# A change to a kernel

A Trainium2 kernel in Tile for eight cores. Each change is traced through the code before it is run; then its result is given, and at the end why.

## The inputs

From the reference program:

~~~python
kernel_name = 'mk_conv_preact_d2_conv_nchw16_9132c0'
~~~

The reference program's inputs, by name, type and shape, before any split over the cores:

~~~text
x: bfloat16 [4, 16, 256, 256]
L0_conv_conv_w: bfloat16 [400, 16, 3, 3]
L0_conv_conv_b: bfloat16 [400]
L1_conv_base_weight: bfloat16 [16, 16, 9, 9]
L1_conv_spline_weight: bfloat16 [16, 16, 9, 9, 8]
L1_conv_spline_scaler: bfloat16 [16, 16, 9, 9]
L1_conv_bias_weight: bfloat16 [16]
~~~

## The kernel

This version passes the check below.

~~~python
import numpy as np
import concourse.bass as bass
from concourse import mybir
from concourse.kernels.custom_comms.mesh import tile_mesh_allgather_device
BF = mybir.dt.bfloat16
F16 = mybir.dt.float16
F32 = mybir.dt.float32
ALU = mybir.AluOpType
ACT = mybir.ActivationFunctionType
AX = mybir.AxisListType
RING = [0, 1, 2, 3, 5, 6, 7, 8]
U_GROUPS = [
    [(6, 1, 3), (11, 2, 2), (16, 1, 3)],
    [(0, 1, 5), (5, 5, 3)],
    [(20, 1, 5), (9, 5, 3)],
]
PITCH = 260
WROWS = 136
G8 = [list(range(8))]
SCALE = 1.0 / 256.0
PL = 66 * 256
def input_shard_spec():
    return {"x": (("core_a", "core_b"), None, None, None)}
def _tables():
    p = np.arange(128)
    ident = np.eye(128, dtype=np.float32)
    sel = np.zeros((128, 2, 32), np.float32)
    for r in range(2):
        sel[p, r, 16 * r + p % 16] = SCALE
    ca = p // 8
    cj = p % 16
    a1 = (ca[:, None] // 2 == ca[None, :] // 2) / 16.0
    a1j = (ca[:, None] // 2 == cj[None, :] // 2) / 16.0
    a2 = (cj[:, None] // 2 == cj[None, :] // 2) / 16.0
    mats = np.concatenate([a1, a1j, a2], axis=1).astype(np.float32)
    small = np.concatenate([ident, sel.reshape(128, 64)], axis=1)
    tab = np.zeros((8, 128, 40), np.float32)
    hf = p // 64
    f = (p // 16) % 4
    dd = np.array([0, 2, 1, 3])[f]
    z = 1.5 - f
    a = np.abs(np.abs(z) - 2)
    g0 = np.maximum(2 - a, 0) ** 3 - 4 * np.maximum(1 - a, 0) ** 3
    gm0 = g0 * (z >= 0)
    for core in range(8):
        h = core & 1
        t = tab[core]
        for k in range(8):
            t[:, k] = 0.5 if k // 2 == core // 2 else 0.0
        m0 = np.where(hf == 0, float(h == 1), 1.0)
        m1 = np.where(hf == 1, float(h == 0), 1.0)
        t[:, 8], t[:, 9] = m0, m1
        t[:, 10], t[:, 11] = g0 * (1 - m0), g0 * (1 - m1)
        t[:, 12], t[:, 13] = gm0 * (1 - m0), gm0 * (1 - m1)
        t[:, 14] = np.where((hf == 0) & (dd == 0) & (h == 0), 0.0, 1.0)
        t[:, 15] = np.where((hf == 1) & (dd == 3) & (h == 1), 0.0, 1.0)
        t[:, 16] = np.where((p // 16) % 2 == 0, float(h == 1), float(h == 0))
        t[:, 17] = 1.5 - f
        t[:, 18] = (f - 1.5) / 2.5
        t[:, 19], t[:, 20] = g0, gm0
        for s in range(4):
            t[:, 25 + s] = dd == s
    return small, mats, tab
def kernel(tc, ins, outs):
    nc = tc.nc
    x, out = ins["x"], outs[0]
    cw, cb = ins["L0_conv_conv_w"], ins["L0_conv_conv_b"]
    bw, sw = ins["L1_conv_base_weight"], ins["L1_conv_spline_weight"]
    sc, bias = ins["L1_conv_spline_scaler"], ins["L1_conv_bias_weight"]
    small_np, mats_np, tab_np = _tables()
    small_d = nc.inline_tensor(small_np, name="small_tab")
    mats_d = nc.inline_tensor(mats_np, name="mats_tab")
    tab_d = nc.inline_tensor(tab_np, name="core_tab")
    xw = nc.dram_tensor("xw_pad", [16, WROWS, PITCH], BF)
    x1d = nc.dram_tensor("x1_rows", [2, 16, 66, 256], BF)
    wspl_d = nc.dram_tensor("w_spline", [2, 4, 16, 144], F16)
    wbase_d = nc.dram_tensor("w_base", [16, 144], F16)
    mine_d = nc.dram_tensor("mine_rows", [16, 128, 256], BF)
    gath = nc.dram_tensor("gath_rows", [8, 16, 128, 256], BF)
    pid = nc.sync.partition_id()
    h128 = (pid % 2) * 128
    h128a = (nc.scalar.partition_id() % 2) * 128
    ctx = tc.sbuf_pool(name="const", bufs=1)
    const = ctx.__enter__()
    small = const.tile([128, 192], F32, name="small")
    mats = const.tile([128, 384], F32, name="mats")
    tab = const.tile([128, 40], F32, name="tab")
    ident = const.tile([128, 128], BF, name="ident")
    sel = const.tile([128, 2, 32], BF, name="sel")
    bias_p = const.tile([128, 1], F32, name="bias_p")
    bias_b = const.tile([128, 1], BF, name="bias_b")
    w1 = const.tile([128, 384], BF, name="w1")
    w2 = const.tile([128, 128], BF, name="w2")
    xj = const.tile([128, 8, 2, 256], BF, name="xj")
    xc = const.tile([128, 8, 2, 256], BF, name="xc")
    xh = const.tile([32, 256], BF, name="xh")
    xch = const.tile([32, 256], BF, name="xch")
    x1 = const.tile([128, 8, 2, 256], BF, name="x1")
    x1h = const.tile([32, 256], BF, name="x1h")
    st2 = const.tile([128, 8, 6], F32, name="st2")
    wt = const.tile([128, 2, 4, 3, 32], F16, name="wt")
    ws = const.tile([128, 3, 32], F16, name="ws")
    eps1 = const.tile([128, 1], F32, name="eps1")
    warm = const.tile([128, 1], F32, name="warm")
    nc.vector.memset(eps1[:], 1e-5)
    nc.scalar.activation(warm[:], eps1[:], ACT.Sqrt)
    with tc.sbuf_pool(name="init", bufs=1) as ini, tc.psum_pool(name="psi", bufs=1) as psi:
        xa = ini.tile([128, 16, 512], BF, name="xa")
        xs = x[0].rearrange("c (s r) w -> (c s) (r w)", s=8)
        for k in range(4):
            nc.sync.dma_start(xa[:, 4 * k:4 * k + 4, :].rearrange("p a b -> p (a b)"), xs[:, 2048 * k:2048 * (k + 1)])
        xo = ini.tile([128, 16, 256], BF, name="xo")
        own = x[0, :, bass.ds(h128, 128), :]
        nc.sync.dma_start(xo[:], own.rearrange("c (s r) w -> c s r w", s=8))
        hl = ini.tile([32, 4, 256], BF, name="hl")
        nc.sync.dma_start(hl[:], bass.AP(x, 124 * 256, [[1024, 2], [65536, 16], [256, 4], [1, 256]]))
        nc.sync.dma_start(xh[:], bass.AP(x, 127 * 256, [[256, 2], [65536, 16], [1, 256]]))
        nc.sync.dma_start(tab[:], tab_d[bass.ds(pid, 1), :, :].rearrange("a p k -> (a p) k"))
        nc.gpsimd.dma_start(small[:], small_d[:, :])
        nc.gpsimd.dma_start(mats[:], mats_d[:, :])
        nc.gpsimd.tensor_copy(ident[:], small[:, 0:128])
        nc.gpsimd.tensor_copy(sel[:].rearrange("p a b -> p (a b)"), small[:, 128:192])
        wn = ini.tile([128, 3, 144], BF, name="wn")
        wr = ini.tile([128, 144], BF, name="wr")
        bn = ini.tile([128, 3], BF, name="bn")
        br = ini.tile([128, 1], BF, name="br")
        for t in range(3):
            k0 = 0
            for (u0, us, n) in U_GROUPS[t]:
                nc.scalar.dma_start(wn[16 * k0:16 * (k0 + n), t, :], bass.AP(cw, u0 * 144, [[us * 144, n], [3600, 16], [1, 144]]))
                nc.scalar.dma_start(bn[16 * k0:16 * (k0 + n), t:t + 1], bass.AP(cb, u0, [[us, n], [25, 16], [1, 1]]))
                k0 += n
        nc.scalar.dma_start(wr[:], bass.AP(cw, 12 * 144, [[0, 8], [3600, 16], [1, 144]]))
        nc.scalar.dma_start(br[:], bass.AP(cb, 12, [[0, 8], [25, 16], [1, 1]]))
        st = ini.tile([128, 16, 6], F32, name="st")
        for k in range(16):
            nc.vector.bn_stats(st[:, k, :], xa[:, k, :])
        mv = ini.tile([128, 2], F32, name="mv")
        nc.vector.bn_aggr(mv[:], st[:].rearrange("p a b -> p (a b)"))
        me = ini.tile([128, 2], F32, name="me")
        nc.vector.tensor_copy(me[:, 0:1], mv[:, 0:1])
        nc.vector.scalar_tensor_tensor(me[:, 1:2], mv[:, 0:1], mv[:, 0:1], mv[:, 1:2], ALU.mult, ALU.add)
        pm = psi.tile([128, 2, 2], F32, name="pm")
        nc.tensor.matmul(pm[:, 0, :], lhsT=mats[:, 0:128], rhs=me[:], start=True, stop=True)
        nc.tensor.matmul(pm[:, 1, :], lhsT=mats[:, 128:256], rhs=me[:], start=True, stop=True)
        gs = ini.tile([128, 2, 2], F32, name="gs")
        nc.vector.tensor_copy(gs[:], pm[:])
        va = ini.tile([128, 2], F32, name="va")
        nc.vector.tensor_mul(va[:], gs[:, :, 0], gs[:, :, 0])
        nc.vector.tensor_sub(va[:], gs[:, :, 1], va[:])
        sd = ini.tile([128, 2], F32, name="sd")
        nc.scalar.activation(sd[:], va[:], ACT.Sqrt, bias=eps1[:])
        rs = ini.tile([128, 2], F32, name="rs")
        nc.vector.reciprocal(rs[:], sd[:])
        nb = ini.tile([128, 2], F32, name="nb")
        nc.vector.scalar_tensor_tensor(nb[:], gs[:, :, 0], -1.0, rs[:], ALU.mult, ALU.mult)
        xn = ini.tile([128, 16, PITCH], BF, name="xn")
        nc.gpsimd.memset(xn[:, :, 0:2], 0.0)
        nc.gpsimd.memset(xn[:, :, 258:260], 0.0)
        hn = ini.tile([32, 4, PITCH], BF, name="hn")
        nc.gpsimd.memset(hn[:], 0.0)
        nc.vector.tensor_scalar(xn[:, :, 2:258], xo[:], rs[:, 0:1], nb[:, 0:1], ALU.mult, ALU.add)
        nc.sync.dma_start(xw[:, 4:132, :].rearrange("c (s r) w -> c s (r w)", s=8), xn[:].rearrange("p r w -> p (r w)"))
        hs = ini.tile([32, 2], F32, name="hs")
        nc.vector.tensor_mul(hs[:, 0:1], rs[0:32, 1:2], tab[0:32, 16:17])
        nc.vector.tensor_mul(hs[:, 1:2], nb[0:32, 1:2], tab[0:32, 16:17])
        nc.vector.tensor_scalar(hn[:, :, 2:258], hl[:], hs[:, 0:1], hs[:, 1:2], ALU.mult, ALU.add)
        nc.sync.dma_start(bass.AP(xw, 0, [[132 * PITCH, 2], [WROWS * PITCH, 16], [1, 4 * PITCH]]), hn[:].rearrange("p r w -> p (r w)"))
        wd = ini.tile([128, 3, 145], BF, name="wd")
        for t in range(3):
            wv = wn[:, t, :].rearrange("p (c k) -> p k c", k=9)
            rv = wr[:].rearrange("p (c k) -> p k c", k=9)
            dv = wd[:, t, 0:144].rearrange("p (k c) -> p k c", k=9)
            nc.vector.tensor_sub(dv[:, 0:4, :], wv[:, 0:4, :], rv[:, 0:4, :])
            nc.vector.tensor_sub(dv[:, 4:8, :], wv[:, 5:9, :], rv[:, 5:9, :])
            nc.vector.tensor_sub(dv[:, 8:9, :], wv[:, 4:5, :], rv[:, 4:5, :])
            nc.vector.tensor_sub(wd[:, t, 144:145], bn[:, t:t + 1], br[:])
        pw1 = psi.tile([128, 384], F32, name="pw1")
        pw2 = psi.tile([128, 128], F32, name="pw2")
        nc.gpsimd.memset(w2[:], 0.0)
        for t in range(3):
            nc.tensor.matmul(pw1[:, 128 * t:128 * t + 128], lhsT=wd[:, t, 0:128], rhs=ident[:], start=True, stop=True)
        for t in range(3):
            nc.tensor.matmul(pw2[32 * t:32 * t + 17, :], lhsT=wd[:, t, 128:145], rhs=ident[:], start=True, stop=True)
        nc.vector.tensor_copy(w1[:], pw1[:])
        for t in range(3):
            nc.vector.tensor_copy(w2[32 * t:32 * t + 17, :], pw2[32 * t:32 * t + 17, :])
        for j in range(4):
            for r in range(2):
                for q in range(2):
                    src = x[0, :, bass.ds(h128a + (4 * j + 2 * q + r), 113), :]
                    src = bass.AP(src.tensor, src.offset, [[65536, 16], [16 * 256, 8], [1, 256]])
                    nc.scalar.dma_start(xj[32 * j + 16 * r:32 * j + 16 * r + 16, :, q, :], src)
        cs = ini.tile([128, 2], F32, name="cs")
        nc.vector.tensor_scalar(cs[:, 0:1], rs[:, 1:2], SCALE, None, ALU.mult)
        nc.vector.tensor_scalar(cs[:, 1:2], nb[:, 1:2], SCALE, None, ALU.mult)
        nc.vector.tensor_scalar(xch[:], xh[:], cs[0:32, 0:1], cs[0:32, 1:2], ALU.mult, ALU.add)
        nc.vector.tensor_scalar(xc[:].rearrange("p a b c -> p (a b c)"), xj[:].rearrange("p a b c -> p (a b c)"), cs[:, 0:1], cs[:, 1:2], ALU.mult, ALU.add)
        swt = ini.tile([128, 2, 9, 72], BF, name="swt")
        sct = ini.tile([128, 2, 9, 9], BF, name="sct")
        bwt = ini.tile([128, 2, 9, 9], BF, name="bwt")
        for oo in range(2):
            nc.gpsimd.dma_start(swt[:, oo].rearrange("p k n -> p (k n)"), bass.AP(sw, oo * 10368, [[648, 16], [20736, 8], [1, 648]]))
            nc.gpsimd.dma_start(sct[:, oo].rearrange("p k n -> p (k n)"), bass.AP(sc, oo * 1296, [[81, 16], [2592, 8], [1, 81]]))
            nc.gpsimd.dma_start(bwt[:, oo].rearrange("p k n -> p (k n)"), bass.AP(bw, oo * 1296, [[81, 16], [2592, 8], [1, 81]]))
        nc.gpsimd.dma_start(bias_b[:], bass.AP(bias, 0, [[0, 8], [1, 16], [1, 1]]))
        nc.gpsimd.tensor_copy(bias_p[:], bias_b[:])
        prod = ini.tile([128, 18, 9, 8], F32, name="prod")
        nc.gpsimd.tensor_tensor(
            prod[:],
            swt[:].rearrange("p o k (n s) -> p (o k) n s", s=8),
            sct[:].rearrange("p o k n -> p (o k) n").unsqueeze(3).to_broadcast([128, 18, 9, 8]),
            ALU.mult,
        )
        acc = ini.tile([128, 2, 72], F32, name="acc")
        bac = ini.tile([128, 2, 9], F32, name="bac")
        pv = prod[:].rearrange("p (o k) n s -> p o k (n s)", o=2)
        nc.gpsimd.tensor_add(acc[:], pv[:, :, 0, :], pv[:, :, 1, :])
        nc.gpsimd.tensor_add(bac[:], bwt[:, :, 0, :], bwt[:, :, 1, :])
        for k in range(2, 9):
            nc.gpsimd.tensor_add(acc[:], acc[:], pv[:, :, k, :])
            nc.gpsimd.tensor_add(bac[:], bac[:], bwt[:, :, k, :])
        av = acc[:].rearrange("p o (n s) -> p (o n) s", s=8)
        dif = ini.tile([128, 18, 4], F32, name="dif")
        nc.gpsimd.tensor_sub(dif[:], av[:, :, 4:8], av[:, :, 0:4])
        lh = ini.tile([128, 2, 4, 18], F16, name="lh")
        nc.gpsimd.tensor_scalar(lh[:, 0].rearrange("p f m -> p m f"), av[:, :, 0:4], 1.0 / 6.0, None, ALU.mult)
        nc.gpsimd.tensor_scalar(lh[:, 1].rearrange("p f m -> p m f"), dif[:], 1.0 / 6.0, None, ALU.mult)
        bh = ini.tile([128, 18], F16, name="bh")
        nc.gpsimd.tensor_copy(bh[:], bac[:].rearrange("p o n -> p (o n)"))
        nc.gpsimd.dma_start(bass.AP(wspl_d, 0, [[18, 128], [2304, 8], [1, 18]]), lh[:].rearrange("p a f m -> p (a f) m"))
        nc.gpsimd.dma_start(bass.AP(wbase_d, 0, [[18, 128], [1, 18]]), bh[:])
        wv_ = ini.tile([128, 2, 16, 9], F16, name="wv_")
        wb_ = ini.tile([128, 16, 9], F16, name="wb_")
        for hf in range(2):
            nc.gpsimd.dma_start(wv_[64 * hf:64 * hf + 64].rearrange("p a o n -> p a (o n)"), bass.AP(wspl_d, 0, [[144, 64], [9216, 2], [1, 144]]))
        nc.gpsimd.dma_start(wb_[:].rearrange("p o n -> p (o n)"), bass.AP(wbase_d, 0, [[0, 8], [144, 16], [1, 144]]))
        nc.gpsimd.memset(wt[:], 0.0)
        wsf = ini.tile([128, 3, 2, 16], F32, name="wsf")
        mk2 = ini.tile([128, 3, 16], F32, name="mk2")
        for r in range(2):
            for fi in range(2):
                for dy in range(3):
                    nc.gpsimd.tensor_copy(wt[:, fi, r + dy, :, 16 * r:16 * r + 16], wv_[:, fi, :, 3 * dy:3 * dy + 3].rearrange("p o x -> p x o"))
            for dy in range(3):
                d = r + dy
                dst = mk2[:] if dy else wsf[:, :, r, :]
                nc.gpsimd.tensor_scalar(dst, wb_[:, :, 3 * dy:3 * dy + 3].rearrange("p o n -> p n o"), tab[:, 25 + d:26 + d], None, ALU.mult)
                if dy:
                    nc.gpsimd.tensor_add(wsf[:, :, r, :], wsf[:, :, r, :], mk2[:])
        nc.gpsimd.tensor_copy(ws[:].rearrange("p a b -> p (a b)"), wsf[:].rearrange("p a r b -> p (a r b)"))
    tctx = tc.sbuf_pool(name="t23", bufs=1, reuse_waits="tile")
    tp = tctx.__enter__()
    t2 = tp.tile([128, 2, 33, 256], BF, name="t2")
    t3 = tp.tile([128, 32, 256], BF, name="t3")
    def load_t2(hf, par, k0, n):
        q = 64 * hf
        o = (32 * hf + k0) * 256 + (16 * PL if par == 0 else 256)
        nc.sync.dma_start(t2[q:q + 64, par, k0:k0 + n, :].rearrange("p r w -> p (r w)"), bass.AP(x1d, o, [[0, 4], [PL, 16], [1, n * 256]]))
    def load_t3(hf, p0, n):
        for i in range(2):
            q = 64 * hf + 32 * i
            o = (32 * hf + p0) * 256 + (256 if i else 16 * PL)
            nc.sync.dma_start(t3[q:q + 32, p0:p0 + n, :].rearrange("p r w -> p (r w)"), bass.AP(x1d, o, [[256, 2], [PL, 16], [1, n * 256]]))
    with (
        tc.sbuf_pool(name="s1", bufs=2, reuse_waits="tile") as s1,
        tc.sbuf_pool(name="s1c", bufs=1, reuse_waits="tile") as s1c,
        tc.sbuf_pool(name="s1e", bufs=7, reuse_waits="tile") as s1e,
        tc.psum_pool(name="pl", bufs=2, reuse_waits="tile") as pl,
        tc.psum_pool(name="pr", bufs=1, reuse_waits="tile") as pr,
    ):
        xcts = []
        for i in range(2):
            t_ = s1c.tile([128, 16, PITCH], BF, name=f"xct{i}")
            nc.gpsimd.memset(t_[:], 1.0)
            xcts.append(t_)
        plane = WROWS * PITCH
        def offsets(t):
            res = []
            for (u0, us, n) in U_GROUPS[t]:
                dy, dx = u0 // 5 - 2, u0 % 5 - 2
                step = 1 if us == 1 else (2 if us == 2 else PITCH)
                res.append((dy, dx, step, n))
            return res
        def k1_(lg, pt, rows, first):
            for t in range(3):
                nc.tensor.matmul(lg[:, t, :], lhsT=w1[:, 128 * t:128 * t + 128], rhs=pt[:, 0, rows, 0:256], start=first, stop=not first)
        def k2_(lg, xt, rows, first):
            for t in range(3):
                nc.tensor.matmul(lg[:, t, :], lhsT=w2[32 * t:32 * t + 17, :], rhs=xt[32 * t:32 * t + 17, rows, 0:256], start=first, stop=not first)
        def post(lg, pt, rows):
            e = s1e.tile([128, 3, 512], BF, name="e")
            ex = s1e.tile([128, 3, 512], BF, name="ex")
            nc.scalar.activation(e[:], lg[:], ACT.Exp)
            nc.vector.tensor_mul(
                ex[:].rearrange("p t (r w) -> p t r w", w=256),
                e[:].rearrange("p t (r w) -> p t r w", w=256),
                pt[:, :, rows, 0:256],
            )
            return e, ex
        def finish(num, den, np_, n, xcv, xv, dst):
            y = s1.tile([128, 512], F32, name="y")
            nx = s1.tile([128, 512], F32, name="nx")
            nc.vector.tensor_scalar(y[:np_, :n], den, SCALE, None, ALU.add)
            nc.vector.tensor_add(nx[:np_, :n], num, xcv)
            nc.vector.reciprocal(y[:np_, :n], y[:np_, :n])
            nc.gpsimd.tensor_mul(nx[:np_, :n], nx[:np_, :n], y[:np_, :n])
            nc.gpsimd.tensor_add(dst, nx[:np_, :n], xv)
        def load_group(gi):
            pt = s1.tile([128, 3, 16, PITCH], BF, name="pt")
            xt = xcts[gi % 2]
            row0 = 16 * gi + 4
            for t in range(3):
                k0 = 0
                for (dy, dx, step, n) in offsets(t):
                    o = (row0 + dy) * PITCH + dx + 2
                    nc.sync.dma_start(
                        pt[16 * k0:16 * (k0 + n), t, :, :].rearrange("p r w -> p (r w)"),
                        bass.AP(xw, o, [[step, n], [plane, 16], [1, 16 * PITCH]]),
                    )
                    k0 += n
                nc.sync.dma_start(
                    xt[32 * t:32 * t + 16, :, :].rearrange("p r w -> p (r w)"),
                    bass.AP(xw, row0 * PITCH + 2, [[plane, 16], [1, 16 * PITCH]]),
                )
            return pt, xt
        pt = s1.tile([128, 3, 16, PITCH], BF, name="pt")
        xt = xcts[1]
        for t in range(3):
            k0 = 0
            for (dy, dx, step, n) in offsets(t):
                for i, row in enumerate((3, 132)):
                    o = (row + dy) * PITCH + dx + 2
                    nc.sync.dma_start(pt[16 * k0:16 * (k0 + n), t, i, 0:256], bass.AP(xw, o, [[step, n], [plane, 16], [1, 256]]))
                k0 += n
            nc.sync.dma_start(xt[32 * t:32 * t + 16, 0:2, 0:256], bass.AP(xw, 3 * PITCH + 2, [[plane, 16], [129 * PITCH, 2], [1, 256]]))
        groups = {}
        with tc.manual_schedule(engines={mybir.EngineType.PE}):
            rows = slice(0, 2)
            lg = pl.tile([128, 3, 512], F32, name="lg")
            k1_(lg, pt, rows, True)
            k2_(lg, xt, rows, False)
            e, ex = post(lg, pt, rows)
            num = pr.tile([128, 512], F32, name="num")
            den = pr.tile([128, 512], F32, name="den")
            for ps, src in ((den, e), (num, ex)):
                for r in range(2):
                    for t in range(3):
                        nc.tensor.matmul(ps[0:32, 0:256], lhsT=sel[:, r, :], rhs=src[:, t, 256 * r:256 * r + 256], start=(r == 0 and t == 0), stop=(r == 1 and t == 2))
            finish(num[0:32, 0:256], den[0:32, 0:256], 32, 256, xch[:], xh[:], x1h[:])
            nc.sync.dma_start(bass.AP(x1d, 16 * PL, [[PL, 16], [1, 256]]), x1h[0:16, :])
            nc.sync.dma_start(bass.AP(x1d, 65 * 256, [[PL, 16], [1, 256]]), x1h[16:32, :])
            es = {}
            acc_ps = {}
            def sel_units(S, half):
                gi, r = S // 2, S % 2
                if r == 0 and half == 0:
                    acc_ps[gi] = (pr.tile([128, 512], F32, name="den"), pr.tile([128, 512], F32, name="num"))
                ps = acc_ps[gi][half]
                for t in range(3):
                    for j in range(4):
                        nc.tensor.matmul(ps[32 * j:32 * j + 32, :], lhsT=sel[:, r, :], rhs=es[4 * S + j][half][:, t, :], start=(r == 0 and t == 0), stop=(r == 1 and t == 2))
                if r == 1 and half == 1:
                    den, num = acc_ps.pop(gi)
                    fl = lambda v: v[:, gi, :, :].rearrange("p m w -> p (m w)")
                    finish(num[:], den[:], 128, 512, fl(xc), fl(xj), fl(x1))
                    nc.vector.bn_stats(st2[:, gi, :], fl(x1))
                    nc.sync.dma_start(
                        bass.AP(x1d, (8 * gi + 1) * 256, [[512, 4], [PL, 32], [1, 512]]),
                        x1[:, gi, :, :].rearrange("p m w -> p (m w)"))
                    hf, g = gi // 4, gi % 4
                    if gi == 0:
                        load_t2(0, 0, 0, 1)
                        load_t2(1, 1, 32, 1)
                    load_t2(hf, 0, 8 * g + 1, 8)
                    load_t2(hf, 1, 8 * g, 8)
                    if gi == 3:
                        load_t2(1, 0, 0, 1)
                    if gi == 4:
                        load_t2(0, 1, 32, 1)
                    for (h_, p0, n) in {1: [(0, 0, 15)], 4: [(0, 15, 17), (1, 0, 7)], 6: [(1, 7, 16)], 7: [(1, 23, 9)]}.get(gi, []):
                        load_t3(h_, p0, n)
            for n in range(0, 64, 2):
                S, j = n // 4, n % 4
                gi, r = S // 2, S % 2
                if r == 0 and j == 0:
                    groups[gi] = load_group(gi)
                pt, xt = groups[gi]
                ra = slice(4 * j + r, 4 * j + 4, 2)
                rb = slice(4 * j + 4 + r, 4 * j + 8, 2)
                lga = pl.tile([128, 3, 512], F32, name="lg")
                k1_(lga, pt, ra, True)
                k2_(lga, xt, ra, False)
                es[n] = post(lga, pt, ra)
                lgb = pl.tile([128, 3, 512], F32, name="lg")
                k2_(lgb, xt, rb, True)
                k1_(lgb, pt, rb, False)
                es[n + 1] = post(lgb, pt, rb)
                if S:
                    sel_units(S - 1, j // 2)
            sel_units(15, 0)
            sel_units(15, 1)
    with (
        tc.sbuf_pool(name="s2", bufs=1, reuse_waits="tile") as s2,
        tc.sbuf_pool(name="s2w", bufs=2, reuse_waits="tile") as s2w,
        tc.psum_pool(name="p2", bufs=2) as p2,
        tc.psum_pool(name="p2s", bufs=1) as p2s,
    ):
        mv = s2.tile([128, 2], F32, name="mv2")
        nc.vector.bn_aggr(mv[:], st2[:].rearrange("p a b -> p (a b)"))
        me = s2.tile([128, 2], F32, name="me2")
        nc.vector.tensor_copy(me[:, 0:1], mv[:, 0:1])
        nc.vector.scalar_tensor_tensor(me[:, 1:2], mv[:, 0:1], mv[:, 0:1], mv[:, 1:2], ALU.mult, ALU.add)
        ev = s2.tile([128, 8, 2], F32, name="ev")
        tile_mesh_allgather_device(tc, ev[:], me[:], "R p f -> S p R f", replica_groups=G8)
        em = s2.tile([128, 2, 8], F32, name="em")
        nc.vector.tensor_mul(em[:], ev[:].rearrange("p r k -> p k r"), tab[:, 0:8].unsqueeze(1).to_broadcast([128, 2, 8]))
        ms = s2.tile([128, 2], F32, name="ms")
        nc.vector.tensor_reduce(ms[:], em[:], axis=AX.X, op=ALU.add)
        pm = p2s.tile([128, 2], F32, name="pm2")
        nc.tensor.matmul(pm[:], lhsT=mats[:, 256:384], rhs=ms[:], start=True, stop=True)
        gs = s2.tile([128, 2], F32, name="gs2")
        nc.vector.tensor_copy(gs[:], pm[:])
        va = s2.tile([128, 1], F32, name="va2")
        nc.vector.tensor_mul(va[:], gs[:, 0:1], gs[:, 0:1])
        nc.vector.tensor_sub(va[:], gs[:, 1:2], va[:])
        sd = s2.tile([128, 1], F32, name="sd2")
        nc.scalar.activation(sd[:], va[:], ACT.Sqrt, bias=eps1[:])
        rs = s2.tile([128, 1], F32, name="rs2")
        nc.vector.reciprocal(rs[:], sd[:])
        nb = s2.tile([128, 1], F32, name="nb2")
        nc.vector.scalar_tensor_tensor(nb[:], gs[:, 0:1], -1.0, rs[:], ALU.mult, ALU.mult)
        zs = s2.tile([128, 1], F32, name="zs")
        nc.vector.tensor_scalar(zs[:], rs[:], 2.5, None, ALU.mult)
        zb = s2.tile([128, 1], F32, name="zb")
        nc.vector.tensor_scalar(zb[:], nb[:], 2.5, tab[:, 17:18], ALU.mult, ALU.add)
        th = s2.tile([128, 1], F32, name="th")
        nc.vector.tensor_mul(th[:], sd[:], tab[:, 18:19])
        nc.vector.tensor_add(th[:], th[:], gs[:, 0:1])
        NG = 2 + 66 * 258
        gt = s2.tile([128, NG], F16, name="gt")
        gm = s2.tile([128, NG], F16, name="gm")
        sl = s2.tile([128, 2 + 32 * 258], F16, name="sl")
        gv = gt[:, 2:].rearrange("p (a r w) -> p a r w", a=2, w=258)
        mv_ = gm[:, 2:].rearrange("p (a r w) -> p a r w", a=2, w=258)
        sv = sl[:, 2:].rearrange("p (r w) -> p r w", w=258)
        zero = s2.tile([128, 132], F16, name="zero")
        nc.gpsimd.memset(zero[:], 0.0)
        z66 = zero[:].rearrange("p (r k) -> p r k", k=2)
        nc.gpsimd.tensor_scalar(gt[:, 0:2], zero[:, 0:2], tab[:, 19:20], None, ALU.add)
        nc.gpsimd.tensor_scalar(gt[:, 2:].rearrange("p (r w) -> p r w", w=258)[:, :, 256:258], z66, tab[:, 19:20], None, ALU.add)
        nc.gpsimd.tensor_scalar(gm[:, 0:2], zero[:, 0:2], tab[:, 20:21], None, ALU.add)
        nc.gpsimd.tensor_scalar(gm[:, 2:].rearrange("p (r w) -> p r w", w=258)[:, :, 256:258], z66, tab[:, 20:21], None, ALU.add)
        nc.gpsimd.memset(sl[:, 0:2], 0.0)
        nc.gpsimd.memset(sv[:, :, 256:258], 0.0)
        for k in range(4):
            nc.scalar.activation(sv[:, 8 * k:8 * k + 8, 0:256], t3[:, 8 * k:8 * k + 8, :], ACT.Silu, bias=nb[:], scale=rs[:])
        nc.vector.tensor_scalar(sv[:, 0, 0:256], sv[:, 0, 0:256], tab[:, 14:15], None, ALU.mult)
        nc.vector.tensor_scalar(sv[:, 31, 0:256], sv[:, 31, 0:256], tab[:, 15:16], None, ALU.mult)
        def feat(k0, kn):
            tin = t2[:, :, k0:k0 + kn, :]
            go, mo = gv[:, :, k0:k0 + kn, 0:256], mv_[:, :, k0:k0 + kn, 0:256]
            ts = [s2w.tile([128, 2, 4, 256], F16, name=nm) for nm in ("fa", "fw", "fw2", "fy2")]
            a, w, w2q, y2 = [t_[:, :, :kn, :] for t_ in ts]
            nc.scalar.activation(a, tin, ACT.Abs, bias=zb[:], scale=zs[:])
            nc.vector.tensor_scalar(mo, tin, th[:], None, ALU.is_ge)
            nc.vector.tensor_scalar(a, a, 2.0, None, ALU.subtract)
            ai = a.bitcast(mybir.dt.int16)
            nc.vector.tensor_scalar(ai, ai, 0x7FFF, None, ALU.bitwise_and)
            nc.vector.tensor_scalar(w, a, 2.0, 2.0, ALU.min, ALU.subtract)
            nc.vector.tensor_scalar(a, a, 1.0, 1.0, ALU.min, ALU.subtract)
            nc.scalar.activation(w2q, w, ACT.Square)
            nc.scalar.activation(y2, a, ACT.Square, scale=2.0)
            nc.vector.tensor_mul(w2q, w2q, w)
            nc.vector.tensor_mul(y2, y2, a)
            nc.vector.tensor_sub(go, y2, w2q)
            nc.gpsimd.tensor_mul(mo, mo, go)
        def fix(par, row, mc, c0, c1):
            nc.vector.tensor_scalar(gv[:, par, row, 0:256], gv[:, par, row, 0:256], tab[:, mc:mc + 1], tab[:, c0:c0 + 1], ALU.mult, ALU.add)
            nc.vector.tensor_scalar(mv_[:, par, row, 0:256], mv_[:, par, row, 0:256], tab[:, mc:mc + 1], tab[:, c1:c1 + 1], ALU.mult, ALU.add)
        feat_rows = [
            [(0, 3), (3, 3), (6, 3)],
            [(9, 4), (13, 4)],
            [(17, 4), (21, 4)],
            [(25, 4), (29, 4)],
        ]
        for st in range(4):
            for k0, kn in feat_rows[st]:
                feat(k0, kn)
            if st == 0:
                fix(0, 0, 8, 10, 12)
            if st == 3:
                fix(1, 32, 9, 11, 13)
            pss = [p2.tile([128, 512], F32, name=f"ps{hf}") for hf in range(2)]
            passes = [(sl, ws[:, dx, :], None, dx) for dx in range(3)]
            for fi, src in ((0, gt), (1, gm)):
                for d in range(4):
                    for dx in range(3):
                        passes.append((src, wt[:, fi, d, dx, :], d, dx))
            for pi, (src, wv, d, dx) in enumerate(passes):
                for j in range(4):
                    for hf in range(2):
                        p0 = 64 * hf
                        if d is None:
                            o, rstep = 2 + (8 * st + 2 * j) * 258 + dx - 1, 258
                        else:
                            o, rstep = 2 + ((d % 2) * 33 + 8 * st + 2 * j + d // 2) * 258 + dx - 1, 258
                        b0 = src[p0:p0 + 64, o:o + 256]
                        rhs = bass.AP(b0.tensor, b0.offset, [list(b0.ap[0]), [rstep, 2], [1, 256]])
                        nc.tensor.matmul(pss[hf][32 * j:32 * j + 32, :], lhsT=wv[p0:p0 + 64, :], rhs=rhs, start=(pi == 0), stop=(pi == len(passes) - 1))
            for hf in range(2):
                o_ = s2w.tile([128, 2, 256], BF, name="o_")
                nc.vector.scalar_tensor_tensor(
                    o_[:].rearrange("p a b -> p (a b)"), pss[hf][:], bias_p[:],
                    x1[:, 4 * hf + st, :, :].rearrange("p a b -> p (a b)"), ALU.add, ALU.add)
                for j in range(4):
                    for r in range(2):
                        p0 = 32 * j + 16 * r
                        nc.sync.dma_start(
                            bass.AP(mine_d, (64 * hf + 16 * st + 4 * j + r) * 256, [[128 * 256, 16], [512, 2], [1, 256]]),
                            o_[p0:p0 + 16, :, :],
                        )
        with tc.collective(replica_groups=G8, shared_outs=[gath[:, :, :, :]], sems=1) as cc:
            (recv,) = cc.sems
            inc = cc.remote_dma_broadcast_einops(
                gath[:, :, :, :].rearrange("r c y w -> (r c y w)").rearrange("(a b) -> a b", a=1024), mine_d[:, :, :].rearrange("c y w -> (c y w)").rearrange("(a b) -> a b", a=128),
                remote_sem=recv, repeat="R p f -> S (R p) f")
            cc.wait_inc(recv, inc, acquire=[gath[:, :, :, :]])
        for b in range(4):
            for h in range(2):
                eng = nc.sync if h else nc.gpsimd
                eng.dma_start(out[b, :, 128 * h:128 * h + 128, :].rearrange("c y w -> c (y w)"), gath[2 * b + h, :, :, :].rearrange("c y w -> c (y w)"))
    tctx.__exit__(None, None, None)
    ctx.__exit__(None, None, None)
~~~

## The check

Each version is built for the chip and then run in the instruction-level simulator with its race detector on. The run must end, and the outputs must be finite and agree with the reference within bounds. A version can fail by a data race, a semaphore race, a deadlock, NaN or inf, wrong values, a read of memory that it has not written, or a refusal by the build. The simulator fills memory that was never written with NaN and refuses most reads of bytes that still belong to an earlier tile. Tile gives a tile its slot at its first write; tiles of one tag take their slots in the order in which the code first writes them, while other ready work may be reordered; a deadlock over slots is found when the kernel is built. The race detector takes semaphore waits and drains, with what follows from them, as order. Queue order serves between TensorE's matmuls and transposes, except in the row-tile case below; on another engine it does not order a compute instruction's write after an earlier compute instruction's read, whatever the distance. It also counts as data races, when nothing orders them, two engines on one PSUM bank and 32-partition quadrant, reads included; two matmuls from different row tiles of one tiling mode into one bank and quadrant; and two Pool instructions in which different Q7 cores both read or both write the same 16 partitions, the cores being counted from each operand's start partition. A wait on an engine's compute instruction covers its earlier compute instructions. Most reads of SBUF or PSUM bytes last written under another tensor's name are refused, padding included.

## Change 1, to the kernel above

~~~diff
--- before.py
+++ after.py
@@ -1,3 +1,4 @@
+import ml_dtypes
 import numpy as np
 import concourse.bass as bass
 from concourse import mybir
@@ -19,11 +20,11 @@
 G8 = [list(range(8))]
 SCALE = 1.0 / 256.0
 PL = 66 * 256
+TW = 488
 def input_shard_spec():
     return {"x": (("core_a", "core_b"), None, None, None)}
 def _tables():
     p = np.arange(128)
-    ident = np.eye(128, dtype=np.float32)
     sel = np.zeros((128, 2, 32), np.float32)
     for r in range(2):
         sel[p, r, 16 * r + p % 16] = SCALE
@@ -33,8 +34,14 @@
     a1j = (ca[:, None] // 2 == cj[None, :] // 2) / 16.0
     a2 = (cj[:, None] // 2 == cj[None, :] // 2) / 16.0
     mats = np.concatenate([a1, a1j, a2], axis=1).astype(np.float32)
-    small = np.concatenate([ident, sel.reshape(128, 64)], axis=1)
-    tab = np.zeros((8, 128, 40), np.float32)
+    ul = [u0 + us * k for grp in U_GROUPS for (u0, us, n) in grp for k in range(n)]
+    perm = np.zeros((100, 4, 24, 16), np.float32)
+    for pp in range(100):
+        for i in range(4):
+            c, u = 4 * i + pp // 25, pp % 25
+            for k, uu in enumerate(ul):
+                perm[pp, i, k, c] = float(u == uu) - float(u == 12)
+    tab = np.zeros((8, 128, TW), np.float32)
     hf = p // 64
     f = (p // 16) % 4
     dd = np.array([0, 2, 1, 3])[f]
@@ -60,17 +67,20 @@
         t[:, 19], t[:, 20] = g0, gm0
         for s in range(4):
             t[:, 25 + s] = dd == s
-    return small, mats, tab
+    tab[:, :, 40:104] = sel.reshape(128, 64)
+    tab[:, :, 104:488] = mats
+    return perm.reshape(100, 4 * 384).astype(ml_dtypes.bfloat16), tab
 def kernel(tc, ins, outs):
     nc = tc.nc
     x, out = ins["x"], outs[0]
     cw, cb = ins["L0_conv_conv_w"], ins["L0_conv_conv_b"]
     bw, sw = ins["L1_conv_base_weight"], ins["L1_conv_spline_weight"]
     sc, bias = ins["L1_conv_spline_scaler"], ins["L1_conv_bias_weight"]
-    small_np, mats_np, tab_np = _tables()
-    small_d = nc.inline_tensor(small_np, name="small_tab")
-    mats_d = nc.inline_tensor(mats_np, name="mats_tab")
+    perm_np, tab_np = _tables()
+    perm_d = nc.inline_tensor(perm_np, name="perm_tab")
     tab_d = nc.inline_tensor(tab_np, name="core_tab")
+    xwh = nc.dram_tensor("x_halo", [16, 2, 5 * PITCH], BF)
+    xjd = nc.dram_tensor("x_rows", [2, 16, 64, 256], BF)
     xw = nc.dram_tensor("xw_pad", [16, WROWS, PITCH], BF)
     x1d = nc.dram_tensor("x1_rows", [2, 16, 66, 256], BF)
     wspl_d = nc.dram_tensor("w_spline", [2, 4, 16, 144], F16)
@@ -79,13 +89,12 @@
     gath = nc.dram_tensor("gath_rows", [8, 16, 128, 256], BF)
     pid = nc.sync.partition_id()
     h128 = (pid % 2) * 128
-    h128a = (nc.scalar.partition_id() % 2) * 128
+    pida = nc.scalar.partition_id()
+    h128a = (pida % 2) * 128
     ctx = tc.sbuf_pool(name="const", bufs=1)
     const = ctx.__enter__()
-    small = const.tile([128, 192], F32, name="small")
-    mats = const.tile([128, 384], F32, name="mats")
-    tab = const.tile([128, 40], F32, name="tab")
-    ident = const.tile([128, 128], BF, name="ident")
+    tab = const.tile([128, TW], F32, name="tab")
+    mats = tab[:, 104:488]
     sel = const.tile([128, 2, 32], BF, name="sel")
     bias_p = const.tile([128, 1], F32, name="bias_p")
     bias_b = const.tile([128, 1], BF, name="bias_b")
@@ -112,26 +121,38 @@
         xo = ini.tile([128, 16, 256], BF, name="xo")
         own = x[0, :, bass.ds(h128, 128), :]
         nc.sync.dma_start(xo[:], own.rearrange("c (s r) w -> c s r w", s=8))
-        hl = ini.tile([32, 4, 256], BF, name="hl")
-        nc.sync.dma_start(hl[:], bass.AP(x, 124 * 256, [[1024, 2], [65536, 16], [256, 4], [1, 256]]))
-        nc.sync.dma_start(xh[:], bass.AP(x, 127 * 256, [[256, 2], [65536, 16], [1, 256]]))
-        nc.sync.dma_start(tab[:], tab_d[bass.ds(pid, 1), :, :].rearrange("a p k -> (a p) k"))
-        nc.gpsimd.dma_start(small[:], small_d[:, :])
-        nc.gpsimd.dma_start(mats[:], mats_d[:, :])
-        nc.gpsimd.tensor_copy(ident[:], small[:, 0:128])
-        nc.gpsimd.tensor_copy(sel[:].rearrange("p a b -> p (a b)"), small[:, 128:192])
-        wn = ini.tile([128, 3, 144], BF, name="wn")
-        wr = ini.tile([128, 144], BF, name="wr")
-        bn = ini.tile([128, 3], BF, name="bn")
-        br = ini.tile([128, 1], BF, name="br")
+        hl = ini.tile([32, 5, 256], BF, name="hl")
+        nc.sync.dma_start(hl[:].rearrange("p r w -> p (r w)"), bass.AP(x, 125 * 256, [[256, 2], [65536, 16], [1, 1280]]))
+        nc.scalar.dma_start(tab[:], tab_d[bass.ds(pida, 1), :, :].rearrange("a p k -> (a p) k"))
+        wn = ini.tile([100, 4, 144], BF, name="wn")
+        wr = ini.tile([100, 4, 145], BF, name="wr")
+        bn = ini.tile([100, 4, 1], BF, name="bn")
+        perm = ini.tile([100, 4, 384], BF, name="perm")
+        nc.scalar.dma_start(wn[:], bass.AP(cw, 0, [[144, 100], [14400, 4], [1, 144]]))
+        nc.scalar.dma_start(perm[:].rearrange("p i m -> p (i m)"), perm_d[:, :])
+        nc.gpsimd.dma_start(bn[:], bass.AP(cb, 0, [[1, 100], [100, 4], [1, 1]]))
+        for r in range(2):
+            src = x[0, :, bass.ds(h128a, 128), :]
+            src = bass.AP(src.tensor, src.offset + r * 256, [[65536, 16], [512, 64], [1, 256]])
+            nc.scalar.dma_start(xjd[r, :, :, :], src)
+        nc.gpsimd.tensor_copy(sel[:].rearrange("p a b -> p (a b)"), tab[:, 40:104])
+        wv = wn[:].rearrange("p i (c k) -> p i k c", k=9)
+        rv = wr[:, :, 0:144].rearrange("p i (k c) -> p i k c", k=9)
+        for a_, b_, n in ((0, 0, 4), (4, 5, 4), (8, 4, 1)):
+            for i in range(4):
+                nc.gpsimd.tensor_copy(rv[:, i, a_:a_ + n, :], wv[:, i, b_:b_ + n, :])
+        nc.gpsimd.tensor_copy(wr[:, :, 144:145], bn[:])
+        pw1 = psi.tile([128, 384], F32, name="pw1")
+        pw2 = psi.tile([128, 128], F32, name="pw2")
+        nc.gpsimd.memset(w2[:], 0.0)
+        for i in range(4):
+            nc.tensor.matmul(pw1[:], lhsT=wr[:, i, 0:128], rhs=perm[:, i, :], start=(i == 0), stop=(i == 3))
         for t in range(3):
-            k0 = 0
-            for (u0, us, n) in U_GROUPS[t]:
-                nc.scalar.dma_start(wn[16 * k0:16 * (k0 + n), t, :], bass.AP(cw, u0 * 144, [[us * 144, n], [3600, 16], [1, 144]]))
-                nc.scalar.dma_start(bn[16 * k0:16 * (k0 + n), t:t + 1], bass.AP(cb, u0, [[us, n], [25, 16], [1, 1]]))
-                k0 += n
-        nc.scalar.dma_start(wr[:], bass.AP(cw, 12 * 144, [[0, 8], [3600, 16], [1, 144]]))
-        nc.scalar.dma_start(br[:], bass.AP(cb, 12, [[0, 8], [25, 16], [1, 1]]))
+            for i in range(4):
+                nc.tensor.matmul(pw2[32 * t:32 * t + 17, :], lhsT=wr[:, i, 128:145], rhs=perm[:, i, 128 * t:128 * t + 128], start=(i == 0), stop=(i == 3))
+        nc.scalar.copy(w1[:], pw1[:])
+        for t in range(3):
+            nc.scalar.copy(w2[32 * t:32 * t + 17, :], pw2[32 * t:32 * t + 17, :])
         st = ini.tile([128, 16, 6], F32, name="st")
         for k in range(16):
             nc.vector.bn_stats(st[:, k, :], xa[:, k, :])
@@ -157,45 +178,31 @@
         xn = ini.tile([128, 16, PITCH], BF, name="xn")
         nc.gpsimd.memset(xn[:, :, 0:2], 0.0)
         nc.gpsimd.memset(xn[:, :, 258:260], 0.0)
-        hn = ini.tile([32, 4, PITCH], BF, name="hn")
+        hn = ini.tile([32, 5, PITCH], BF, name="hn")
         nc.gpsimd.memset(hn[:], 0.0)
+        hm = ini.tile([32, 4, PITCH], BF, name="hm")
+        nc.gpsimd.memset(hm[:], 0.0)
         nc.vector.tensor_scalar(xn[:, :, 2:258], xo[:], rs[:, 0:1], nb[:, 0:1], ALU.mult, ALU.add)
         nc.sync.dma_start(xw[:, 4:132, :].rearrange("c (s r) w -> c s (r w)", s=8), xn[:].rearrange("p r w -> p (r w)"))
         hs = ini.tile([32, 2], F32, name="hs")
         nc.vector.tensor_mul(hs[:, 0:1], rs[0:32, 1:2], tab[0:32, 16:17])
         nc.vector.tensor_mul(hs[:, 1:2], nb[0:32, 1:2], tab[0:32, 16:17])
-        nc.vector.tensor_scalar(hn[:, :, 2:258], hl[:], hs[:, 0:1], hs[:, 1:2], ALU.mult, ALU.add)
-        nc.sync.dma_start(bass.AP(xw, 0, [[132 * PITCH, 2], [WROWS * PITCH, 16], [1, 4 * PITCH]]), hn[:].rearrange("p r w -> p (r w)"))
-        wd = ini.tile([128, 3, 145], BF, name="wd")
-        for t in range(3):
-            wv = wn[:, t, :].rearrange("p (c k) -> p k c", k=9)
-            rv = wr[:].rearrange("p (c k) -> p k c", k=9)
-            dv = wd[:, t, 0:144].rearrange("p (k c) -> p k c", k=9)
-            nc.vector.tensor_sub(dv[:, 0:4, :], wv[:, 0:4, :], rv[:, 0:4, :])
-            nc.vector.tensor_sub(dv[:, 4:8, :], wv[:, 5:9, :], rv[:, 5:9, :])
-            nc.vector.tensor_sub(dv[:, 8:9, :], wv[:, 4:5, :], rv[:, 4:5, :])
-            nc.vector.tensor_sub(wd[:, t, 144:145], bn[:, t:t + 1], br[:])
-        pw1 = psi.tile([128, 384], F32, name="pw1")
-        pw2 = psi.tile([128, 128], F32, name="pw2")
-        nc.gpsimd.memset(w2[:], 0.0)
-        for t in range(3):
-            nc.tensor.matmul(pw1[:, 128 * t:128 * t + 128], lhsT=wd[:, t, 0:128], rhs=ident[:], start=True, stop=True)
-        for t in range(3):
-            nc.tensor.matmul(pw2[32 * t:32 * t + 17, :], lhsT=wd[:, t, 128:145], rhs=ident[:], start=True, stop=True)
-        nc.vector.tensor_copy(w1[:], pw1[:])
-        for t in range(3):
-            nc.vector.tensor_copy(w2[32 * t:32 * t + 17, :], pw2[32 * t:32 * t + 17, :])
+        nc.vector.tensor_scalar(hm[:, :, 2:258], hl[:, 1:5, :], hs[:, 0:1], hs[:, 1:2], ALU.mult, ALU.add)
+        for s_ in range(2):
+            nc.sync.dma_start(
+                bass.AP(xw, (2 if s_ == 0 else 132) * PITCH, [[WROWS * PITCH, 16], [1, (2 + s_) * PITCH]]),
+                hm[16 * s_:16 * s_ + 16, s_:2 * s_ + 2, :].rearrange("p r w -> p (r w)"))
+        nc.gpsimd.tensor_scalar(hn[:, :, 2:258], hl[:], rs[0:32, 1:2], nb[0:32, 1:2], ALU.mult, ALU.add)
+        nc.gpsimd.dma_start(xwh[:, :, :].rearrange("c s m -> s c m"), hn[:].rearrange("p r w -> p (r w)"))
+        nc.gpsimd.tensor_copy(xh[:], hl[:, 2, :])
         for j in range(4):
-            for r in range(2):
-                for q in range(2):
-                    src = x[0, :, bass.ds(h128a + (4 * j + 2 * q + r), 113), :]
-                    src = bass.AP(src.tensor, src.offset, [[65536, 16], [16 * 256, 8], [1, 256]])
-                    nc.scalar.dma_start(xj[32 * j + 16 * r:32 * j + 16 * r + 16, :, q, :], src)
+            nc.gpsimd.dma_start(xj[32 * j:32 * j + 32, :, :, :].rearrange("p g q w -> p g (q w)"), bass.AP(xjd, j * 512, [[16384, 32], [2048, 8], [1, 512]]))
         cs = ini.tile([128, 2], F32, name="cs")
         nc.vector.tensor_scalar(cs[:, 0:1], rs[:, 1:2], SCALE, None, ALU.mult)
         nc.vector.tensor_scalar(cs[:, 1:2], nb[:, 1:2], SCALE, None, ALU.mult)
-        nc.vector.tensor_scalar(xch[:], xh[:], cs[0:32, 0:1], cs[0:32, 1:2], ALU.mult, ALU.add)
-        nc.vector.tensor_scalar(xc[:].rearrange("p a b c -> p (a b c)"), xj[:].rearrange("p a b c -> p (a b c)"), cs[:, 0:1], cs[:, 1:2], ALU.mult, ALU.add)
+        nc.gpsimd.tensor_scalar(xch[:], xh[:], cs[0:32, 0:1], cs[0:32, 1:2], ALU.mult, ALU.add)
+        for g in range(8):
+            nc.gpsimd.tensor_scalar(xc[:, g].rearrange("p b c -> p (b c)"), xj[:, g].rearrange("p b c -> p (b c)"), cs[:, 0:1], cs[:, 1:2], ALU.mult, ALU.add)
         swt = ini.tile([128, 2, 9, 72], BF, name="swt")
         sct = ini.tile([128, 2, 9, 9], BF, name="sct")
         bwt = ini.tile([128, 2, 9, 9], BF, name="bwt")
@@ -251,6 +258,8 @@
         nc.gpsimd.tensor_copy(ws[:].rearrange("p a b -> p (a b)"), wsf[:].rearrange("p a r b -> p (a r b)"))
     tctx = tc.sbuf_pool(name="t23", bufs=1, reuse_waits="tile")
     tp = tctx.__enter__()
+    ynx = [[tp.tile([128, 512], F32, name=f"{nm}{i}") for nm in ("y", "nx")] for i in range(2)]
+    fcount = [0]
     t2 = tp.tile([128, 2, 33, 256], BF, name="t2")
     t3 = tp.tile([128, 32, 256], BF, name="t3")
     def load_t2(hf, par, k0, n):
@@ -282,34 +291,40 @@
                 step = 1 if us == 1 else (2 if us == 2 else PITCH)
                 res.append((dy, dx, step, n))
             return res
-        def k1_(lg, pt, rows, first):
+        def k1_(lg, rp, first):
             for t in range(3):
-                nc.tensor.matmul(lg[:, t, :], lhsT=w1[:, 128 * t:128 * t + 128], rhs=pt[:, 0, rows, 0:256], start=first, stop=not first)
-        def k2_(lg, xt, rows, first):
+                nc.tensor.matmul(lg[:, t, :], lhsT=w1[:, 128 * t:128 * t + 128], rhs=rp, start=first, stop=not first)
+        def k2_(lg, rx, first):
             for t in range(3):
-                nc.tensor.matmul(lg[:, t, :], lhsT=w2[32 * t:32 * t + 17, :], rhs=xt[32 * t:32 * t + 17, rows, 0:256], start=first, stop=not first)
-        def post(lg, pt, rows):
+                nc.tensor.matmul(lg[:, t, :], lhsT=w2[32 * t:32 * t + 17, :], rhs=rx[32 * t:32 * t + 17], start=first, stop=not first)
+        def post(lg, px):
             e = s1e.tile([128, 3, 512], BF, name="e")
             ex = s1e.tile([128, 3, 512], BF, name="ex")
             nc.scalar.activation(e[:], lg[:], ACT.Exp)
             nc.vector.tensor_mul(
                 ex[:].rearrange("p t (r w) -> p t r w", w=256),
                 e[:].rearrange("p t (r w) -> p t r w", w=256),
-                pt[:, :, rows, 0:256],
+                px,
             )
             return e, ex
         def finish(num, den, np_, n, xcv, xv, dst):
-            y = s1.tile([128, 512], F32, name="y")
-            nx = s1.tile([128, 512], F32, name="nx")
+            y, nx = ynx[fcount[0] % 2]
+            fcount[0] += 1
             nc.vector.tensor_scalar(y[:np_, :n], den, SCALE, None, ALU.add)
             nc.vector.tensor_add(nx[:np_, :n], num, xcv)
             nc.vector.reciprocal(y[:np_, :n], y[:np_, :n])
             nc.gpsimd.tensor_mul(nx[:np_, :n], nx[:np_, :n], y[:np_, :n])
             nc.gpsimd.tensor_add(dst, nx[:np_, :n], xv)
+        def load_xt(xt, src, o, pl_, run):
+            for t in range(3):
+                nc.sync.dma_start(
+                    xt[32 * t:32 * t + 16, :, :].rearrange("p r w -> p (r w)")[:, 0:run],
+                    bass.AP(src, o, [[pl_, 16], [1, run]]))
         def load_group(gi):
             pt = s1.tile([128, 3, 16, PITCH], BF, name="pt")
             xt = xcts[gi % 2]
             row0 = 16 * gi + 4
+            load_xt(xt, xw, row0 * PITCH + 2, plane, 16 * PITCH)
             for t in range(3):
                 k0 = 0
                 for (dy, dx, step, n) in offsets(t):
@@ -319,37 +334,37 @@
                         bass.AP(xw, o, [[step, n], [plane, 16], [1, 16 * PITCH]]),
                     )
                     k0 += n
-                nc.sync.dma_start(
-                    xt[32 * t:32 * t + 16, :, :].rearrange("p r w -> p (r w)"),
-                    bass.AP(xw, row0 * PITCH + 2, [[plane, 16], [1, 16 * PITCH]]),
-                )
             return pt, xt
-        pt = s1.tile([128, 3, 16, PITCH], BF, name="pt")
-        xt = xcts[1]
-        for t in range(3):
-            k0 = 0
-            for (dy, dx, step, n) in offsets(t):
-                for i, row in enumerate((3, 132)):
-                    o = (row + dy) * PITCH + dx + 2
-                    nc.sync.dma_start(pt[16 * k0:16 * (k0 + n), t, i, 0:256], bass.AP(xw, o, [[step, n], [plane, 16], [1, 256]]))
-                k0 += n
-            nc.sync.dma_start(xt[32 * t:32 * t + 16, 0:2, 0:256], bass.AP(xw, 3 * PITCH + 2, [[plane, 16], [129 * PITCH, 2], [1, 256]]))
+        def load_halo():
+            pt = s1.tile([128, 3, 16, PITCH], BF, name="pt")
+            pv = pt[:].rearrange("p t r w -> p t (r w)")
+            for t in range(3):
+                k0 = 0
+                for (dy, dx, step, n) in offsets(t):
+                    nc.sync.dma_start(
+                        pv[16 * k0:16 * (k0 + n), t, 0:1556],
+                        bass.AP(xwh, (2 + dy) * PITCH + dx + 2, [[step, n], [10 * PITCH, 16], [1, 1556]]))
+                    k0 += n
+            load_xt(xcts[1], xwh, 2 * PITCH + 2, 10 * PITCH, 1556)
+            return pt
         groups = {}
         with tc.manual_schedule(engines={mybir.EngineType.PE}):
-            rows = slice(0, 2)
+            pt = load_halo()
+            hv = lambda v: v.rearrange("p (s w) -> p s w", s=2)[:, :, 0:256]
             lg = pl.tile([128, 3, 512], F32, name="lg")
-            k1_(lg, pt, rows, True)
-            k2_(lg, xt, rows, False)
-            e, ex = post(lg, pt, rows)
-            num = pr.tile([128, 512], F32, name="num")
-            den = pr.tile([128, 512], F32, name="den")
-            for ps, src in ((den, e), (num, ex)):
-                for r in range(2):
-                    for t in range(3):
-                        nc.tensor.matmul(ps[0:32, 0:256], lhsT=sel[:, r, :], rhs=src[:, t, 256 * r:256 * r + 256], start=(r == 0 and t == 0), stop=(r == 1 and t == 2))
-            finish(num[0:32, 0:256], den[0:32, 0:256], 32, 256, xch[:], xh[:], x1h[:])
-            nc.sync.dma_start(bass.AP(x1d, 16 * PL, [[PL, 16], [1, 256]]), x1h[0:16, :])
-            nc.sync.dma_start(bass.AP(x1d, 65 * 256, [[PL, 16], [1, 256]]), x1h[16:32, :])
+            k1_(lg, hv(pt[:, 0].rearrange("p r w -> p (r w)")[:, 0:2600]), True)
+            k2_(lg, hv(xcts[1][:].rearrange("p r w -> p (r w)")[:, 0:2600]), False)
+            he, hex_ = post(lg, pt[:].rearrange("p t r w -> p t (r w)")[:, :, 0:2600].rearrange("p t (s w) -> p t s w", s=2)[:, :, :, 0:256])
+            def halo_sel():
+                num = pr.tile([128, 512], F32, name="num")
+                den = pr.tile([128, 512], F32, name="den")
+                for ps, src in ((den, he), (num, hex_)):
+                    for r in range(2):
+                        for t in range(3):
+                            nc.tensor.matmul(ps[0:32, 0:256], lhsT=sel[:, r, :], rhs=src[:, t, 256 * r:256 * r + 256], start=(r == 0 and t == 0), stop=(r == 1 and t == 2))
+                finish(num[0:32, 0:256], den[0:32, 0:256], 32, 256, xch[:], xh[:], x1h[:])
+                nc.gpsimd.dma_start(bass.AP(x1d, 16 * PL, [[PL, 16], [1, 256]]), x1h[0:16, :])
+                nc.gpsimd.dma_start(bass.AP(x1d, 65 * 256, [[PL, 16], [1, 256]]), x1h[16:32, :])
             es = {}
             acc_ps = {}
             def sel_units(S, half):
@@ -365,21 +380,9 @@
                     fl = lambda v: v[:, gi, :, :].rearrange("p m w -> p (m w)")
                     finish(num[:], den[:], 128, 512, fl(xc), fl(xj), fl(x1))
                     nc.vector.bn_stats(st2[:, gi, :], fl(x1))
-                    nc.sync.dma_start(
+                    nc.gpsimd.dma_start(
                         bass.AP(x1d, (8 * gi + 1) * 256, [[512, 4], [PL, 32], [1, 512]]),
                         x1[:, gi, :, :].rearrange("p m w -> p (m w)"))
-                    hf, g = gi // 4, gi % 4
-                    if gi == 0:
-                        load_t2(0, 0, 0, 1)
-                        load_t2(1, 1, 32, 1)
-                    load_t2(hf, 0, 8 * g + 1, 8)
-                    load_t2(hf, 1, 8 * g, 8)
-                    if gi == 3:
-                        load_t2(1, 0, 0, 1)
-                    if gi == 4:
-                        load_t2(0, 1, 32, 1)
-                    for (h_, p0, n) in {1: [(0, 0, 15)], 4: [(0, 15, 17), (1, 0, 7)], 6: [(1, 7, 16)], 7: [(1, 23, 9)]}.get(gi, []):
-                        load_t3(h_, p0, n)
             for n in range(0, 64, 2):
                 S, j = n // 4, n % 4
                 gi, r = S // 2, S % 2
@@ -389,13 +392,15 @@
                 ra = slice(4 * j + r, 4 * j + 4, 2)
                 rb = slice(4 * j + 4 + r, 4 * j + 8, 2)
                 lga = pl.tile([128, 3, 512], F32, name="lg")
-                k1_(lga, pt, ra, True)
-                k2_(lga, xt, ra, False)
-                es[n] = post(lga, pt, ra)
+                k1_(lga, pt[:, 0, ra, 0:256], True)
+                k2_(lga, xt[:, ra, 0:256], False)
+                es[n] = post(lga, pt[:, :, ra, 0:256])
                 lgb = pl.tile([128, 3, 512], F32, name="lg")
-                k2_(lgb, xt, rb, True)
-                k1_(lgb, pt, rb, False)
-                es[n + 1] = post(lgb, pt, rb)
+                k2_(lgb, xt[:, rb, 0:256], True)
+                k1_(lgb, pt[:, 0, rb, 0:256], False)
+                es[n + 1] = post(lgb, pt[:, :, rb, 0:256])
+                if n == 0:
+                    halo_sel()
                 if S:
                     sel_units(S - 1, j // 2)
             sel_units(15, 0)
@@ -406,6 +411,18 @@
         tc.psum_pool(name="p2", bufs=2) as p2,
         tc.psum_pool(name="p2s", bufs=1) as p2s,
     ):
+        load_t2(0, 0, 0, 9)
+        load_t2(0, 1, 0, 9)
+        load_t2(1, 0, 0, 9)
+        load_t2(1, 1, 0, 9)
+        for k_ in range(3):
+            for hf in range(2):
+                load_t3(hf, 8 * k_, 8)
+            for hf in range(2):
+                load_t2(hf, 0, 8 * k_ + 9, 8)
+                load_t2(hf, 1, 8 * k_ + 9, 8)
+        for hf in range(2):
+            load_t3(hf, 24, 8)
         mv = s2.tile([128, 2], F32, name="mv2")
         nc.vector.bn_aggr(mv[:], st2[:].rearrange("p a b -> p (a b)"))
         me = s2.tile([128, 2], F32, name="me2")
~~~

### Trace

1. The hunks in order.
- `_tables`: drops `ident`; adds `perm` as bf16; folds `sel` and `mats` into `tab` columns 40:104 and 104:488.
- DRAM: adds `xwh` and `xjd`. The const tiles `small`, `mats` and `ident` go.
- Init: `hl` grows to 5 rows. `tab` loads on the scalar queue. `wn`, `wr` and `bn` take a 100-partition layout. `pw1` and `pw2` become accumulating matmuls against `perm`, copied out by ScalarE.
- Halo: adds `hm` (masked, to `xw`); `hn` grows to 5 rows (now unmasked, to `xwh`). `xh` becomes a Pool copy, and `xj` comes through `xjd`.
- `xc` moves to Pool in 8 pieces.
- `y` and `nx` move to pool `t23` as two fixed pairs.
- Stage 1: `k1_`, `k2_` and `post` take views. Adds `load_halo`, and `halo_sel` after n=0. `x1d` stores go to gpsimd. `t2` and `t3` loads move into stage 2.

2. Weights. `wn[pp,i]` reads row `100*i+pp`. The old code used row `25*c+u`, so c = 4i + pp//25 and u = pp%25, as in `perm`. Column k*16+c with k = 0..23 over `ul` gives 128t+16k+c, the old unit order. Unit 12 is not in `ul`, so each column holds one +1 and one −1 in total. The fp32 sum w_u − w_12 is rounded once to bf16, as `wd` was. Tap order: `(0,0,4),(4,5,4),(8,4,1)` equals the old 0:4, 5:9, 4. Column 144 is `bn`, written in full. The last `cw` element is 99*144+3*14400+144 = 57600 = 400*144, in bounds.

3. PSUM in init. `pw1` is 384 fp32, one bank, start at i=0 and stop at i=3. `pw2` runs t outermost, so each group closes before the next opens, and the outputs start at 0, 32 and 64. Could one group's start clear another's bits? The Trainium skill's PSUM page limits the clear to the bank times the quadrants written, and 17 partitions stay in one quadrant. K=100 starts at partition 0 for every matmul here, so no second row tile appears. ScalarE may read PSUM and writes SBUF. Closed.

4. Are rows of `xw` read that nobody writes now? The interior covers 4..131. `s_=0` writes 2 rows at row 2 from `hm[0:16,0:2]`, global 126 and 127. `s_=1` writes 3 rows at 132 from `hm[16:32,1:4]`, global 128..130. Rows 0, 1 and 135 are now unwritten. Lowest read: gi=0, dy=−2, dx=−2, offset 2*260. Highest: gi=7, dy=2, dx=2, 118*260+4+4160 = 134*260+4, four columns into row 134. The other gi=7 pieces end lower. Every byte is written, the side columns by the memsets of `xn` and, in the halo rows, of `hm`.

5. `xwh`. Side 0 of `hl` is global 125..129, side 1 is 126..130, centre index 2 = rows 127 and 128. A piece starts at (2+dy)*260+dx+2 and runs 1556. At dy=2, dx=2: 1044+1556 = 2600, exactly the channel plane. At dy=−2, dx=−2: 0. Channel 15 ends at 41600, the tensor's size. Element 1300 of the run is the same position on side 1. The views take 0:256 and 1300:1556 of `pt`, so the unwritten tail from 1556 is untouched. All eight offsets per t fill 128 partitions.

6. The halo is unmasked now. On h=0 the row-127 result goes to `x1d` slot 0 as a real value where it was formerly made from zeroed rows. Does it leak? `fix(0,0,8,10,12)` multiplies by m0 = 0 for hf=0, h=0, and column 14 zeroes `sl` row 0; the other end uses columns 9 and 15. The value is finite, so the products are clean.

7. `xj`. `xjd[r,c,m]` is row 2m+r. The read `j*512 + 16384*(16r+c) + 2048*g` gives m = 2j+8g+q, that is row 16g+4j+2q+r, as before. In the source AP, 32768+256+63*512+256 = 65536 at h=1, r=1, inside a channel. `src.offset + r*256` adds an integer to an offset already taken from a runtime slice; the class is not printed, but `h128a` itself was added to integers earlier.

8. Pool legality. The new operands of `rv`, `sel`, `hn`, `xh`, `xch` and `xc[:, g]` all sit in SBUF and start at partition 0, so core k meets the same 16 partitions each time. `hn` memset then `tensor_scalar`, and `xj` DMA then `xc`, are dependencies Tile tracks. No PSUM operand reaches Pool: `finish` reads `num` and `den` on VectorE only.

9. Slots. `pt`: halo takes slot 0, group 0 slot 1, group 1 waits for the halo's matmul and multiply, which come before n=8. `lg`: halo, lga(0), then lgb(0) waits for the halo Exp, which depends only on earlier matmuls. `e`/`ex`: he, e0, e1 are live, 3 of 7, until `halo_sel`. Later, at j=2, the eighth `ex` waits for `sel_units(S-1,1)`; that PE work follows the lgb matmuls and needs no eighth `ex`. `den`/`num`: the halo pair is freed by its `finish` before `sel_units(0,0)` at n=4. No cycle.

10. `xcts[1]`: memset 1.0, halo rows land on 32t..32t+15 only, so the ones row 32t+16 survives. Group 1's load waits for the halo's `k2_`. The `ynx` pairs alternate, halo on pair 0, gi=0 on pair 1, gi=1 on pair 0; Vector rewriting after Pool's read is a tracked cross-engine dependency.

11. Stage 2 loads. Per half and parity: rows 0..8, then 9..16, 17..24, 25..32, all 33. `t3`: 0, 8, 16, 24, eight rows each. Highest slot: parity 1, hf=1, k=32 gives 65, the halo store; parity 0 gives slot 64 of r=1. Slot 0 of r=0 and slot 65 of r=1 are never read, also by `t3`, whose top is 32+31+2 = 65. Gpsimd stores precede these reads through `x1d` dependencies.

12. Space in stage 2, bytes per partition, rounded to 32. Const 31264. `t23` 8192+33792+16384 = 58368. `s2`: 34080*2+16544+288+480 = 85472. `s2w` 32768+2048 = 34816. Sum 209920 against about 212,800 (about 208 KiB on the SBUF page), about 2,900 spare. Temporaries of the imported allgather are not printed; its payload is 64 bytes. Stage 1: 89632+49920+16640+43008 = 199200.

13. Remaining operands. `mats` is a slice of `tab`, F32 like `me` and `ms`, with 104+384 = 488. The removed names `ident`, `small`, `wd` and `br` have no later use. `inline_tensor` with a bf16 array is new; its limits are not printed.

14. Weighing. No fault was found. Residual risks are the margin of about 2,900 bytes and the builder's bf16 inline table. The riskiest new access is the halo read of `xwh` to its last byte, closed by 1044+1556 = 2600 against `[10 * PITCH, 16]`. The forecast is that the version will pass.

Verdict before the run: it passes the check (chance of passing: 80 in 100).

### Result

The version passed the check.

## Why change 1 passed

A near version produced NaN or inf:

~~~text
concourse.bass_interp.WorkerFailure: Worker process crashed during simulation: 1 (exit code 1), 2 (exit code 1), 3 (exit code 1), 4 (exit code 1), 5 (exit code 1), 6 (exit code 1), 7 (exit code 1), 8 (exit code 1)
Worker 1 raised bass_rust.NonfiniteError: xw_pad has 160 nan elements, 0.04807692307692308%
(The other workers' errors are in this exception's `raised`, and on stderr.)
~~~

From that version to this one:

~~~diff
--- before.py
+++ after.py
@@ -181,5 +181,5 @@
         hn = ini.tile([32, 5, PITCH], BF, name="hn")
         nc.gpsimd.memset(hn[:], 0.0)
-        hm = ini.tile([32, 3, PITCH], BF, name="hm")
+        hm = ini.tile([32, 4, PITCH], BF, name="hm")
         nc.gpsimd.memset(hm[:], 0.0)
         nc.vector.tensor_scalar(xn[:, :, 2:258], xo[:], rs[:, 0:1], nb[:, 0:1], ALU.mult, ALU.add)
@@ -188,9 +188,9 @@
         nc.vector.tensor_mul(hs[:, 0:1], rs[0:32, 1:2], tab[0:32, 16:17])
         nc.vector.tensor_mul(hs[:, 1:2], nb[0:32, 1:2], tab[0:32, 16:17])
-        nc.vector.tensor_scalar(hm[:, :, 2:258], hl[:, 1:4, :], hs[:, 0:1], hs[:, 1:2], ALU.mult, ALU.add)
+        nc.vector.tensor_scalar(hm[:, :, 2:258], hl[:, 1:5, :], hs[:, 0:1], hs[:, 1:2], ALU.mult, ALU.add)
         for s_ in range(2):
             nc.sync.dma_start(
-                bass.AP(xw, (2 if s_ == 0 else 132) * PITCH, [[WROWS * PITCH, 16], [1, 2 * PITCH]]),
-                hm[16 * s_:16 * s_ + 16, s_:s_ + 2, :].rearrange("p r w -> p (r w)"))
+                bass.AP(xw, (2 if s_ == 0 else 132) * PITCH, [[WROWS * PITCH, 16], [1, (2 + s_) * PITCH]]),
+                hm[16 * s_:16 * s_ + 16, s_:2 * s_ + 2, :].rearrange("p r w -> p (r w)"))
         nc.gpsimd.tensor_scalar(hn[:, :, 2:258], hl[:], rs[0:32, 1:2], nb[0:32, 1:2], ALU.mult, ALU.add)
         nc.gpsimd.dma_start(xwh[:, :, :].rearrange("c s m -> s c m"), hn[:].rearrange("p r w -> p (r w)"))
~~~

The easiest break was the right-hand tail of `xw`. For gi=7, `row0` is 116, and the five-offset piece `(20, 1, 5)` starts at 118*260 + k for k = 0..4. Each run is `16 * PITCH` = 4160, so it ends at 134*260 + k and takes k columns of row 134.

This version writes that row. At `s_=1` the DMA stores `(2 + s_) * PITCH` elements at row 132 from `hm[16:32, 1:4]`, covering rows 132 to 134. `hl[:, 1:5, :]` supplies the fourth row of `hm`.

The near version wrote two rows, 132 and 133. The message fits the piece exactly: 0+1+2+3+4 = 10 unwritten elements per channel, times 16 channels, is 160. Its percentage implies 332800 elements, which is 5*16*4160. The message names only `xw_pad`, but among the reads of `xw` only the five-offset pieces move that many elements, and of those only this one reaches row 134.

The rule comes from the check's statement: memory never written is NaN, and the message shows a read of it refused. The strays land in columns 256 to 259 of the last row of `pt`, while the compute reads `0:256`, so no result would have used them (not run). In the kernel before the change, the four-row write at row 132 filled rows 132 to 135.

On a chip. No chip run of this version is shown, and a pass in the simulator leaves that open.

The trace in hindsight. The forecast was right. Step 4 decided it: it followed gi=7 to "four columns into row 134" and matched that with three rows written at 132. The recount agrees, and the near run's 160 elements fit the same piece. Step 14 ranked the `xwh` end as riskiest, but the near failure was in `xw`; the closing line was already in step 4.



The result settles three doubts that rested on unprinted code: the integer added to `src.offset` (step 7), the space used by the imported allgather beside the about 2,900 spare bytes (step 12), and the bf16 inline table (step 13).

To carry over. When a change trims the padding rows it writes, compute the last element of every flat, shifted run that reads the buffer, including columns the compute later discards, and check that each is written.
